# A change to a kernel

A Trainium2 kernel in raw Bass. Each change is traced through the code before it is run; then its result is given, and at the end why.

## The inputs

From the reference program:

~~~python
kernel_name = 'mk_adaln_d4_jaxref_r8_fcd7f0'
~~~

The reference program's inputs, by name, type and shape:

~~~text
L0_attn_hidden_states: float32 [2, 1024, 128]
L0_attn_W_in: float32 [512, 128]
L0_attn_conv_w: float32 [256, 1, 4]
L0_attn_conv_b: float32 [256]
L0_attn_W_x: float32 [40, 256]
L0_attn_W_dt: float32 [256, 8]
L0_attn_b_dt: float32 [256]
L0_attn_W_out: float32 [128, 256]
L0_attn_A_log: float32 [256, 16]
L0_attn_D: float32 [256]
L0_ffn_w_gate: float32 [352, 128]
L0_ffn_w_up: float32 [352, 128]
L0_ffn_w_down: float32 [128, 352]
L0_c: float32 [2, 128]
L0_wmod: float32 [128, 768]
L1_attn_W_q: float32 [128, 128]
L1_attn_b_q: float32 [128]
L1_attn_W_k: float32 [128, 128]
L1_attn_b_k: float32 [128]
L1_attn_W_v: float32 [128, 128]
L1_attn_b_v: float32 [128]
L1_attn_W_o: float32 [128, 128]
L1_attn_b_o: float32 [128]
L1_ffn_weight: float32 [128, 128]
L1_ffn_aux_weight1: float32 [128, 128]
L1_ffn_aux_weight2: float32 [128, 128]
L1_ffn_bias: float32 [128]
L1_c: float32 [2, 128]
L1_wmod: float32 [128, 768]
L2_attn_w_qkv: float32 [128, 384]
L2_attn_w_out: float32 [128, 128]
L2_ffn_gate_w: float32 [8, 128]
L2_ffn_wi_gate: float32 [8, 512, 128]
L2_ffn_wi_up: float32 [8, 512, 128]
L2_ffn_wo: float32 [8, 128, 512]
L2_c: float32 [2, 128]
L2_wmod: float32 [128, 768]
L3_attn_Wq: float32 [128, 128]
L3_attn_Wk: float32 [128, 128]
L3_attn_Wv: float32 [128, 128]
L3_attn_Wo: float32 [128, 128]
L3_attn_lambda_q1: float32 [8]
L3_attn_lambda_k1: float32 [8]
L3_attn_lambda_q2: float32 [8]
L3_attn_lambda_k2: float32 [8]
L3_attn_ln_w: float32 [16]
L3_attn_ln_b: float32 [16]
L3_ffn_gate_w: float32 [128, 8]
L3_ffn_w1: float32 [8, 128, 512]
L3_ffn_w2: float32 [8, 512, 128]
L3_c: float32 [2, 128]
L3_wmod: float32 [128, 768]
~~~

## The kernel

This version passes the check below. Parts that the changes do not touch are left out, as marked.

~~~python
from contextlib import ExitStack
import numpy as np
import concourse.bass as bass
from concourse import mybir
ALU = mybir.AluOpType
ACT = mybir.ActivationFunctionType
F32 = mybir.dt.float32
BF16 = mybir.dt.bfloat16
U32 = mybir.dt.uint32
I32 = mybir.dt.int32
AX_X = mybir.AxisListType.X
P = 128
D = 128
B, S = 2, 1024
NTOK = B * S
NT = NTOK // P
TPB = S // P
CH = 512
NCH = NTOK // CH
TPC = CH // P
CPB = S // CH
NL = 4
LN_EPS = 1e-5
DI, DS, DTR, KC = 256, 16, 8, 4
ET = DI // P
FI, FB = 352, 16
# ... lines 27 to 30 left out
NH, DH = 16, 8
L1_EPS = 1e-6
# ... lines 33 to 38 left out
NE, FE = 8, 512
# ... lines 40 to 48 left out
        self.sem, self.n = sem, 0
    def up(self):
        self.n += 1
        return self.sem, 1
    def now(self):
        return self.sem, self.n
# ... lines 55 to 57 left out
def _program(nc, A, out, top):
    def sem(name):
        return top.enter_context(nc.semaphore(name))
    def sb(name, shape, dt=F32, ctx=top):
        return ctx.enter_context(nc.sbuf_tensor("sb_" + name, shape, dt))
    pe, dv, ac, gp, sp = nc.tensor, nc.vector, nc.scalar, nc.gpsimd, nc.sync
    ps = top.enter_context(nc.psum_tensor("ps", [P, 8, CH], F32))
    x = sb("x", [P, NT, D])
    hT = sb("hT", [P, NTOK])
    xn = sb("xn", [P, NT, D])
    ident = sb("ident", [P, P])
    modF = sb("modF", [P, NL, 4, B])
    gate = sb("gate", [P, NL, 2, B, D])
# ... lines 71 to 73 left out
    meanvar = sb("meanvar", [P, NT, 2])
    half = sb("half", [P, NT])
    rstd = sb("rstd", [P, NT])
    w = {}
    late = ("w_f2_in", "w_f2_up", "w_f2_out", "c_f2_zero", "c_f2_iota", "c_f2_ids", "c_f2_block")
# ... lines 79 to 84 stand in the diff
    wguT = sb("f0_wguT", [P, 2, FI], ctx=f0_ctx)
# ... lines 86 to 90 left out
    ld = {}
# ... lines 92 to 98 left out
    v_step, a_step, g_step = Tally(sem("v_step")), Tally(sem("a_step")), Tally(sem("g_step"))
    ln_stat, ln_rstd, ln_xn = sem("ln_stat"), sem("ln_rstd"), sem("ln_xn")
    ln_tr, ln_hT = sem("ln_tr"), sem("ln_hT")
    x_new = sem("x_new")
    wo_gated, v_out, mixed = sem("wo_gated"), sem("v_out"), sem("mixed")
    moe_filled = sem("moe_filled")
    def measure(c):
        ts = range(c * TPC, (c + 1) * TPC)
        for t in ts:
            i = dv.bn_stats(stats[:, t, :], x[:, t, :])
        i.then_inc(*v_step.up())
        dv.wait_ge(*v_step.now())
        for t in ts:
            i = dv.bn_aggr(meanvar[:, t, :], stats[:, t, :])
# ... lines 113 to 131 stand in the diff
    def modulate(layer, part, nth):
        for c in range(NCH):
            b = c * CH // S
            ac.wait_ge(ln_tr, NCH * nth + c + 1)
            ac.activation(hT[:, c * CH:(c + 1) * CH], ps[:, c, :], ACT.Identity,
                          scale=modF[:, layer, part * 2 + 1, b:b + 1],
                          bias=modF[:, layer, part * 2, b:b + 1]).then_inc(ln_hT, 1)
    def features(e, nth, c):
        e.wait_ge(ln_hT, NCH * nth + c + 1)
# ... lines 141 to 144 left out
        blk = lambda a: a.rearrange("p (k i) -> p k i", i=FB)
        wide = lambda a: a.unsqueeze(2).to_broadcast([rows, nb, FB])
        dv.tensor_reduce(sc, blk(src), AX_X, ALU.max, apply_absolute_value=True).then_inc(*v_step.up())
# ... lines 148 to 181 left out
    gate_sign, gate_ready, f0_quant = sem("gate_sign"), sem("gate_ready"), sem("f0_quant")
# ... lines 183 to 194 left out
    def scalar_start():
# ... lines 196 to 204 left out
        ac.activation(mod0[:, 1].rearrange("p b d -> p (b d)"), ps[:, 3, B * D:], ACT.Identity, bias=1.0).then_inc(mod_act, 1)
        ac.wait_ge(mod_mm, MOD_ROWS)
        ac.activation(g_flat, g_ps, ACT.Copy).then_inc(mod_act, 1)
        ac.wait_ge(mod_act, ACT_GATE)
        ac.activation(g_ps, g_ps, ACT.Abs).then_inc(mod_act, 1)
# ... lines 210 to 216 stand in the diff
        gp.tensor_scalar(g_flat, g_flat, 0.0, 2.0, ALU.is_ge, ALU.mult).then_inc(gate_sign, 1)
        gp.wait_ge(gate_sign, 1)
        gp.tensor_scalar(g_flat, g_flat, -1.0, None, ALU.add).then_inc(gate_sign, 1)
    def tensor_start():
# ... lines 221 to 229 left out
        for i, (part, b) in enumerate([(3, 0), (3, 1), (4, 0), (4, 1)]):
# ... lines 231 to 233 left out
        rows = [(l, b, part) for l in range(NL) for part in (2, 5) for b in range(B)]
        for i, (l, b, part) in enumerate(rows):
# ... lines 236 to 238 left out
    def vector_start():
# ... lines 240 to 246 stand in the diff
            r = FKT[k % 3]
# ... lines 248 to 259 left out
    def layer0_mixer(ctx):
        wi, wx, wdt, wo = w["w_l0_in"], w["w_l0_x"], w["w_l0_dt"], w["w_l0_out"]
        vec, alog = w["w_l0_vec"], w["w_l0_alog"]
        xp = sb("xp", [P, ET, B, KC - 1 + S], ctx=ctx)
        gz = sb("gz", [P, ET, NTOK], ctx=ctx)
# ... lines 265 to 271 stand in the diff
        bc3 = sb("bc3", [3 * 2 * DS, NTOK], BF16, ctx=ctx)
        bcr = xn[:].rearrange("p t d -> p (t d)")[32:64, :]
# ... lines 274 to 284 left out
        brow, crow_mm, crow = sem("brow"), sem("crow_mm"), sem("crow")
# ... lines 286 to 293 left out
        NQ, LAG, NB_ = len(steps), 3, 3
        per_b, per_n = NQ // B, ET * CPB
# ... lines 296 to 447 left out
        def vector_scan():
# ... lines 449 to 457 left out
            for q in range(NQ + LAG):
# ... lines 459 to 474 left out
                if p >= 0 and p % per_b == per_b - 1:
# ... lines 476 to 482 left out
                    for e in range(ET):
                        dst = u[:, e, b * S:(b + 1) * S]
                        dv.wait_ge(y_step, YSTEP * b + e + 1)
# ... lines 486 to 491 stand in the diff
                        dv.wait_ge(y_mm, c + 1)
                        dv.tensor_tensor(xs, xs, ps[:, 3, :].rearrange("p (t d) -> p t d", t=TPC),
# ... lines 494 to 499 stand in the diff
            ac.activation(negA[:], alog[:], ACT.Exp).then_inc(negA_exp, 1)
            for k in range(ET * NCH, 2 * ET * NCH):
                e, c = divmod(k, NCH)
                ac.wait_ge(xz_mm, k + 1)
                ac.activation(gz[:, e - ET, c * CH:(c + 1) * CH], ps[:, k % 4, :], ACT.Relu).then_inc(xz_z, 1)
# ... lines 505 to 517 left out
            def decay(q):
                b, n, e, hf = steps[q]
                t0 = b * S + hf * CH
                ac.wait_ge(rows_step, ROWS * (b + 1))
                if q >= SL:
                    ac.wait_ge(scanned, q - SL + 1)
                ac.activation(dA[:, q % SL, :], dt[:, e, t0:t0 + CH], ACT.Exp,
                              scale=negA[:, e, n:n + 1]).then_inc(decayed, 1)
# ... lines 526 to 541 left out
        def gpsimd():
# ... lines 543 to 556 left out
            for q, (b, n, e, hf) in enumerate(steps):
# ... lines 558 to 560 left out
                if q >= SL:
# ... lines 562 to 567 stand in the diff
# ... lines 568 to 572 left out
# ... lines 573 to 578 stand in the diff
        tmp = sb("f0_tmp", [P, 2, G * FI], ctx=ctx)
        small = sb("f0_small", [P, 2, G * HB], ctx=ctx)
# ... lines 581 to 592 left out
# ... lines 593 to 605 stand in the diff
            dv.wait_ge(gate_ready, 1)
# ... lines 607 to 622 left out
            def hidden(t):
                g, j, z = t // G, t % G, t % 2
                dv.wait_ge(silu, t + 1)
                if g >= 2:
                    dv.wait_ge(h_tr, t - 2 * G + 1)
                dv.tensor_tensor(hh[:, g % 2, j, :], sg[:, z, :], ps[:, 2 + 2 * z, 0:FI], ALU.mult).then_inc(hid, 1)
            def x_add(g):
# ... lines 630 to 637 stand in the diff
            quantise_h(1)
            for g, (downs, ups) in enumerate(rounds):
                if g < NG:
                    flat = hh[:, g % 2].rearrange("p t n -> p (t n)")
                    dv.wait_ge(hid, (g + 1) * G)
# ... lines 643 to 651 left out
                for u_ in ups:
                    hidden(u_ * G + G - 1)
# ... lines 654 to 669 stand in the diff
            pe.wait_ge(*ld["ident"])
# ... lines 671 to 744 left out
# ... lines 745 to 754 stand in the diff
        kv = sb("l1_kv", [P, B, D], ctx=ctx)
# ... lines 756 to 901 stand in the diff
                dv.wait_ge(tanh, c + 1)
                dv.tensor_tensor(tc_, tc_, gate[:, 1, 1, b, :].unsqueeze(1).to_broadcast([P, TPC, D]),
# ... lines 904 to 915 stand in the diff
# ... lines 916 to 941 left out
    def project_scalar(mod_nth):
        for c in range(NCH):
            ac.wait_ge(ln_tr, NCH * mod_nth + c + 1)
            ac.activation(hT[:, c * CH:(c + 1) * CH], ps[:, c, :], ACT.Copy).then_inc(ln_hT, 1)
    def project_vector(nth, stage):
        for c in range(NCH):
# ... lines 948 to 955 stand in the diff
# ... lines 956 to 972 left out
        mp = sb("l2_mp", [HG * TPB, 2, 3, P], BF16, ctx=ctx)
        pT = sb("l2_pT", [P, 2, HG, CH], ctx=ctx)
# ... lines 975 to 981 stand in the diff
# ... lines 982 to 986 left out
# ... lines 987 to 993 stand in the diff
# ... lines 994 to 996 left out
        for splits, _ in turns:
# ... lines 998 to 1016 left out
            def outputs(s):
                done = 0
                if s + 2 < NSET:
                    yield ("stack", s + 2), s
                for qc in range(CPB):
                    n_kt = (qc + 1) * TPC
                    pending = None
                    for kt in range(n_kt):
                        q0 = max(qc * CH, kt * P)
                        width = (qc + 1) * CH - q0
                        for h in range(HG):
                            done += width / 2
                            yield ("score", s, qc, kt, h, q0, width), s + done / out_cost
                        if kt == 1 and s + qc > 0:
                            yield ("back", 2 * s + qc - 1), s + done / out_cost
                        if pending:
                            yield pending, s + done / out_cost
                            done += pending[4] * 2
                        pending = ("pv", s, qc, kt, width)
                        yield None, s + done / out_cost
                    yield pending, s + done / out_cost
                    yield ("copy", 2 * s + qc), s + done / out_cost
                yield None, None
# ... lines 1040 to 1063 left out
        def tensor():
# ... lines 1065 to 1084 left out
            for step in steps:
# ... lines 1086 to 1131 left out
                elif kind == "back":
                    u = s
                    pe.wait_ge(oT_copy, u + 1)
                    for t in range(TPC):
                        tt = pe.transpose(ps[:, 6 + u % 2, t * P:(t + 1) * P], oT[:, 0, t * P:(t + 1) * P], ident[:])
                    tt.then_inc(oT_tr, 1)
# ... lines 1138 to 1144 stand in the diff
                    c, j = units[u]
                    cs_ = slice(c * CH, (c + 1) * CH)
# ... lines 1147 to 1156 left out
            for step in steps:
# ... lines 1158 to 1167 left out
                elif kind == "copy":
# ... lines 1169 to 1171 left out
                        ac.wait_ge(oT_tr, u)
# ... lines 1173 to 1179 stand in the diff
            for i in range(2):
                dv.memset(ks[i][64:R + 3], 1.0).then_inc(const, 1)
            for b in range(B):
                dv.tensor_tensor(wog[:, b], wo[:], gate[:, 2, 0, b, :], ALU.mult).then_inc(wo_gated, 1)
            dv.wait_ge(ln_tr, NCH * 4)
# ... lines 1185 to 1245 left out
            for t in range(NT):
                dv.tensor_tensor(xn[:, t, :].rearrange("p (h e) -> p h e", h=NH), o[:, t, :, 0:DH],
# ... lines 1248 to 1254 stand in the diff
                    cs_ = slice(c * CH, (c + 1) * CH)
# ... lines 1256 to 1261 stand in the diff
                for j in range(2):
# ... lines 1263 to 1303 left out
    def layer3_mixer(ctx):
        wqkv, wo, vec, lamv, rope = w["w_l3_qkv"], w["w_l3_o"], w["w_l3_vec"], w["w_l3_lam"], w["c_l3_rope"]
        NQ = 2 * H3
# ... lines 1307 to 1314 left out
        wog = sb("l3_wog", [P, B, D], ctx=ctx)
# ... lines 1316 to 1320 left out
        qkv_mm, rope_out = sem("l3_qkvmm"), sem("l3_rope")
        prod_v, prod_g, sum_v, sum_g = sem("l3_prodv"), sem("l3_prodg"), sem("l3_sumv"), sem("l3_sumg")
# ... lines 1323 to 1329 stand in the diff
        counts = [0, 0]
# ... lines 1331 to 1348 left out
        def tensor():
            turn(6, 6)
            pe.wait_ge(*ld["rest"])
            for t in range(NT):
# ... lines 1353 to 1358 left out
                pe.matmul(ps[:, 5 + 2 * z, 0:D], hT[:, t * P:(t + 1) * P], wqkv[:, W1:W1 + D],
                          start=True, stop=True).then_inc(qkv_mm, 1)
            pe.wait_ge(wo_gated, WO + B)
            pe.wait_ge(rope_out, 3 * NT)
# ... lines 1363 to 1369 stand in the diff
            def softmax_exp(b):
                scf = sc[:, b * TPB:(b + 1) * TPB].rearrange("p t c n m -> p (t c n) m")
                ac.wait_ge(soft, SOFT * b + 2)
                ac.activation(scf, scf, ACT.Exp, scale=L3_SCORE).then_inc(exped, 1)
# ... lines 1374 to 1380 left out
            for b in range(B):
                ss = rms[:, b * TPB * H3:(b + 1) * TPB * H3]
                ac.wait_ge(ms, 3 * (b + 1))
# ... lines 1384 to 1390 stand in the diff
            dv.tensor_tensor(lp[:], lamv[:, 0], lamv[:, 1], ALU.mult).then_inc(*v_step.up())
# ... lines 1392 to 1478 left out
            for b in range(B):
# ... lines 1480 to 1483 left out
                dv.tensor_tensor(af(b), af(b), ss.unsqueeze(2).to_broadcast([P, n, E3]), ALU.mult).then_inc(*v_step.up())
                dv.wait_ge(*v_step.now())
                dv.wait_ge(lam_v, LAM)
                dv.tensor_tensor(af(b), af(b), lb[:, 0, :].unsqueeze(1).to_broadcast([P, n, E3]), ALU.mult).then_inc(*v_step.up())
                dv.wait_ge(*v_step.now())
# ... lines 1489 to 1495 stand in the diff
                gp.tensor_tensor(src[:, :, 0:2], src[:, :, 0:2], src[:, :, 2:4], ALU.add).then_inc(*g_step.up())
                gp.wait_ge(*g_step.now())
# ... lines 1498 to 1509 left out
            for t in range(NT):
# ... lines 1511 to 1514 left out
                gp.wait_ge(soft, SOFT * (t // TPB + 1))
                gp.wait_ge(v_out, V0 + NT)
                gp.wait_ge(sum_g, n - 1)
# ... lines 1518 to 1523 stand in the diff
# ... lines 1524 to 1535 left out
    def experts(ctx, l, gw, w_in, w_up, w_out, func, capacity, loads):
        nth = l - 2
        stage = 2 * l + 1
# ... lines 1539 to 1542 left out
        rows = sb(tag + "rows", [P, 2, NT, D], ctx=ctx)
# ... lines 1544 to 1561 left out
        blk = sb(tag + "blk", [P, 4, NE], ctx=ctx)
# ... lines 1563 to 1578 left out
        HT = NT // 2
        r0 = 3 * nth
# ... lines 1581 to 1733 left out
        def tensor_routing():
# ... lines 1735 to 1748 left out
            for k in range(2):
                for hf in range(2):
                    pe.wait_ge(rt_hot, 6 * nth + 3 * k + 2 + hf)
                    for t in range(hf * HT, (hf + 1) * HT):
                        i = pe.matmul(ps[:, 5, 0:2 * NBLK], at_off[k][:, t, :], at_blk[:, k, t].rearrange("p a b -> p (a b)"),
# ... lines 1754 to 1760 stand in the diff
            for c in range(NCH):
                ac.wait_ge(rows_tr, NCH * nth + c + 1)
                ac.activation(rows[:, 0, c * TPC:(c + 1) * TPC, :], ps[:, c, :].rearrange("p (t d) -> p t d", d=D),
                              ACT.Copy).then_inc(rows_out, 1)
# ... lines 1765 to 1869 left out
        def rows_back(e, k):
            for j in range(NBUF):
                e.wait_ge(s_out[j], (nth + 1) * NBLK // NBUF * 16)
            for c in range(NCH):
                t0, t1 = c * TPC, (c + 1) * TPC
                e.dma_start(rows[:, k, t0:t1, :], ysum[k * NTOK + t0 * P:k * NTOK + t1 * P, :]
                            .rearrange("(t p) d -> p t d", p=P)).then_inc(y_back[c], 16)
        def gpsimd_sums():
            for c in range(2):
# ... lines 1879 to 1884 stand in the diff
                ts = slice(c * TPC, (c + 1) * TPC)
                y0, y1 = rows[:, 0, ts, :], rows[:, 1, ts, :]
# ... lines 1887 to 1892 left out
                dv.tensor_tensor(y0, y0, gate[:, l, 1, b, :].unsqueeze(1).to_broadcast([P, TPC, D]),
                                 ALU.mult).then_inc(*v_step.up())
# ... lines 1895 to 1906 stand in the diff
        gpsimd_tables()
# ... lines 1908 to 1933 left out
        ts = slice(c * TPC, (c + 1) * TPC)
# ... lines 1935 to 1940 left out
def laid_out(inp):
# ... lines 1942 to 1954 left out
    out["w_l0_out"] = tile(T(inp["L0_attn_W_out"]))
# ... lines 1956 to 1966 left out
    out["w_f0_dn"] = np.ascontiguousarray(inp["L0_ffn_w_down"])
# ... lines 1968 to 1975 stand in the diff
    out["c_l1_decr"] = np.tile(dec, (P, 1))
    out["c_l1_blk"] = np.kron(np.eye(NH), np.ones((DH, DH))).astype(f)
    out["w_l1_ffn"] = np.ascontiguousarray(np.stack([inp["L1_ffn_weight"].T, inp["L1_ffn_aux_weight1"],
                                                     inp["L1_ffn_aux_weight2"]], 1))
    wq, wk, wv = np.split(inp["L2_attn_w_qkv"], 3, 1)
# ... lines 1981 to 2034 left out
~~~

## The check

Each version is built for the chip and then run in the instruction-level simulator with its race detector on. The run must end, and the outputs must be finite and agree with the reference within bounds. A version can fail by a data race, a semaphore race, a deadlock, NaN or inf, wrong values, a read of memory that it has not written, or a refusal by the build. The simulator fills memory that was never written with NaN and refuses most reads of bytes that still belong to an earlier tile.

## Change 1, to the kernel above

~~~diff
--- before.py
+++ after.py
@@ -79,6 +79,8 @@
     for name in A:
         if name[:2] in ("w_", "c_") and name.split("_")[1] not in ("mod", "f3") and name not in late:
             w[name] = sb("s" + name, list(A[name].shape), A[name].dtype)
+    l1_rows3 = sb("l1_rows3", [96, 4 * D], BF16)
+    l1_sel3 = sb("l1_sel3", [96, P], BF16)
     f0_ctx = ExitStack()
     f0_tmp = sb("f0w_tmp", [P, 2, FI], ctx=f0_ctx)
     f0_small = sb("f0w_small", [P, 2, HB], ctx=f0_ctx)
@@ -113,19 +115,30 @@
         i.then_inc(ln_stat, 1)
     def x_ready(e, stage):
         e.wait_ge(ln_stat, NCH * (stage + 1))
-    def deviations(stage):
-        x_ready(gp, stage)
-        gp.tensor_scalar(rstd[:], meanvar[:, :, 1], LN_EPS, None, ALU.add).then_inc(*g_step.up())
+    def deviations(stage, c):
+        ts = slice(c * TPC, (c + 1) * TPC)
+        gp.wait_ge(ln_stat, NCH * stage + c + 1)
+        gp.tensor_scalar(rstd[:, ts], meanvar[:, ts, 1], LN_EPS, None, ALU.add).then_inc(*g_step.up())
         gp.wait_ge(*g_step.now())
-        gp.tensor_tensor(rstd[:], rstd[:], half[:], ALU.pow).then_inc(ln_rstd, 1)
-    def normalise(stage):
-        dv.wait_ge(ln_rstd, stage + 1)
-        for t in range(NT):
-            dv.tensor_scalar(xn[:, t, :], x[:, t, :], meanvar[:, t, 0:1], rstd[:, t:t + 1],
-                             ALU.subtract, ALU.mult).then_inc(ln_xn, 1)
+        gp.tensor_tensor(rstd[:, ts], rstd[:, ts], half[:, ts], ALU.pow).then_inc(ln_rstd, 1)
+    def normalise(stage, c):
+        dv.wait_ge(ln_rstd, NCH * stage + c + 1)
+        for t in range(c * TPC, (c + 1) * TPC):
+            i = dv.tensor_scalar(xn[:, t, :], x[:, t, :], meanvar[:, t, 0:1], rstd[:, t:t + 1],
+                                 ALU.subtract, ALU.mult)
+        i.then_inc(ln_xn, 1)
+    def close_chunk(stage, c):
+        dv.wait_ge(x_new, NCH * stage + c + 1)
+        measure(c)
+        if c > 0:
+            normalise(stage + 1, c - 1)
+        if c == NCH - 1:
+            normalise(stage + 1, c)
+    def normalised(e, stage, c):
+        e.wait_ge(ln_xn, NCH * stage + c + 1)
     def turn(stage, nth):
         for c in range(NCH):
-            pe.wait_ge(ln_xn, NT * stage + (c + 1) * TPC)
+            normalised(pe, stage, c)
             for t in range(TPC):
                 i = pe.transpose(ps[:, c, t * P:(t + 1) * P], xn[:, c * TPC + t, :], ident[:])
             i.then_inc(ln_tr, 1)
@@ -210,7 +223,8 @@
     def gpsimd_start():
         gp.memset(half[:], -0.5).then_inc(*g_step.up())
         gp.wait_ge(*g_step.now())
-        deviations(0)
+        for c in range(NCH):
+            deviations(0, c)
         gp.wait_ge(a_step.sem, 1)
         gp.tensor_copy(silb[:], silc[:].unsqueeze(3).to_broadcast([P, NL, B, P])).then_inc(mod_silb, 1)
         gp.wait_ge(mod_act, ACT_GATE)
@@ -240,7 +254,8 @@
         dv.wait_ge(*ld["x"])
         for c in range(NCH):
             measure(c)
-        normalise(0)
+        for c in range(NCH):
+            normalise(0, c)
         wgu, wdn = w["w_f0_gu"], w["w_f0_dn"]
         dv.wait_ge(*ld["f0"])
         for k in range(6):
@@ -265,7 +280,7 @@
         u = sb("u", [P, ET, NTOK], ctx=ctx)
         dt = sb("dt", [P, ET, NTOK], ctx=ctx)
         dtu = sb("dtu", [P, ET, NTOK], ctx=ctx)
-        dtr = sb("dtr", [DTR, NTOK], ctx=ctx)
+        dtr = xn[:].rearrange("p t d -> p (t d)")[0:DTR, :]
         negA = sb("negA", [P, ET, DS], ctx=ctx)
         skip = sb("skip", [P, ET, P], ctx=ctx)
         wog = sb("wog", [P, B, ET, D], ctx=ctx)
@@ -486,6 +501,9 @@
                         dv.tensor_tensor(dst, dst, gz[:, e, b * S:(b + 1) * S], ALU.mult).then_inc(y_step, 1)
                         dv.wait_ge(y_step, YSTEP * b + ET + 2 * e + 1)
                         dv.tensor_scalar(dst, dst, 0.0, 1.0, ALU.max, ALU.min).then_inc(y_step, 1)
+                    if b == B - 1:
+                        for c in range(b * CPB):
+                            normalise(1, c)
                     for hf in range(CPB):
                         c = b * CPB + hf
                         xs = x[:, c * TPC:(c + 1) * TPC, :]
@@ -494,6 +512,8 @@
                                          ALU.add).then_inc(x_new, 1)
                         dv.wait_ge(x_new, c + 1)
                         measure(c)
+            for c in range((B - 1) * CPB, NCH):
+                normalise(1, c)
         def scalar():
             modulate(0, 0, 0)
             ac.wait_ge(*ld["l0"])
@@ -562,6 +582,11 @@
                     gp.wait_ge(acc, q - SL + 1)
                 gp.tensor_tensor(gs[:, q % SL, :], hs[:, q % SL, :], cs[:, k % 2, hf * CH:(hf + 1) * CH],
                                  ALU.mult).then_inc(times_c, 1)
+                if q % per_b == 16 and b > 0:
+                    for c in range((b - 1) * CPB, b * CPB):
+                        deviations(1, c)
+            for c in range((B - 1) * CPB, NCH):
+                deviations(1, c)
         dv.wait_ge(mod_mm, MOD_ROWS)
         ac.wait_ge(mod_mm, MOD_ROWS)
         gp.wait_ge(mod_mm, MOD_ROWS)
@@ -573,6 +598,35 @@
         gpsimd()
     with ExitStack() as ctx:
         layer0_mixer(ctx)
+    l1_wog = w["w_l0_in"][:, 0:B * D].rearrange("p (b d) -> p b d", b=B)
+    l1_bog = w["w_l0_in"][:, B * D:2 * B * D].rearrange("p (b d) -> p b d", b=B)
+    l1_w123 = w["w_l0_out"][:, 0, :]
+    l1_const = sem("l1_const")
+    ROWS3 = 2 * B + 1
+    def gpsimd_layer1_constants():
+        rows, wo = w["w_l1_rows"], w["w_l1_o"]
+        gp.wait_ge(*ld["rest"])
+        gp.wait_ge(gate_ready, 1)
+        for b in range(B):
+            gp.tensor_tensor(l1_wog[:, b], wo[:], gate[:, 1, 0, b, :], ALU.mult).then_inc(l1_const, 1)
+            gp.tensor_tensor(l1_bog[:, b], rows[:, 2 * D:3 * D], gate[:, 1, 0, b, :], ALU.mult).then_inc(l1_const, 1)
+        gp.memset(l1_sel3[:], 0.0).then_inc(*g_step.up())
+        gp.tensor_copy(l1_rows3[:], rows[0:96]).then_inc(*g_step.up())
+        gp.wait_ge(*g_step.now())
+        gp.wait_ge(l1_const, 2 * B)
+        for r0 in (0, 32, 64):
+            gp.memset(l1_sel3[r0:r0 + 1, :], 1.0)
+        for r0, rest in ((32, 1), (64, 2)):
+            part, exact = l1_rows3[r0:r0 + 32], rows[r0:r0 + 32]
+            for _ in range(rest):
+                gp.tensor_tensor(exact, exact, part, ALU.subtract).then_inc(*g_step.up())
+                gp.wait_ge(*g_step.now())
+                i = gp.tensor_copy(part, exact)
+                if (r0, _) != (64, 1):
+                    i.then_inc(*g_step.up())
+                    gp.wait_ge(*g_step.now())
+        i.then_inc(l1_const, 1)
+        gp.wait_ge(l1_const, ROWS3)
     def layer0_ffn(ctx):
         G = TPC
         NG = NT // G
@@ -593,13 +647,12 @@
         def vector_modulate():
             hg = hm[:, 0:G, :]
             bc = lambda k: mod0[:, k, 0, :].unsqueeze(1).to_broadcast([P, G, D])
-            dv.wait_ge(ln_xn, NT + G)
+            normalised(dv, 1, 0)
             dv.wait_ge(mod_act, ACT_MOD0)
             dv.tensor_tensor(hg, xn[:, 0:G, :], bc(1), ALU.mult).then_inc(*v_step.up())
             dv.wait_ge(*v_step.now())
             dv.tensor_tensor(hg, hg, bc(0), ALU.add).then_inc(*v_step.up())
         def vector():
-            normalise(1)
             dv.wait_ge(wt_tr, 1)
             dv.tensor_copy(wguT[:], ps[:, 5:7, 0:FI]).then_inc(wt, 1)
             dv.wait_ge(wt_tr, 2)
@@ -630,8 +683,7 @@
                 xs = x[:, g * G:(g + 1) * G, :]
                 dv.wait_ge(down_mm, (g + 1) * G)
                 dv.tensor_tensor(xs, xs, ps[:, 6 + g % 2, :].rearrange("p (t d) -> p t d", t=G), ALU.add).then_inc(x_new, 1)
-                dv.wait_ge(x_new, NCH + g + 1)
-                measure(g)
+                close_chunk(1, g)
             quantise_h(0)
             for t in range(G):
                 hidden(t)
@@ -654,16 +706,18 @@
                 if g + 2 < NG:
                     quantise_h(g + 2)
         def gpsimd():
-            deviations(1)
             for g in range(1, NG):
                 b = g * G // TPB
                 hg = hm[:, g * G:(g + 1) * G, :]
                 bc = lambda k: mod0[:, k, b, :].unsqueeze(1).to_broadcast([P, G, D])
-                gp.wait_ge(ln_xn, NT + (g + 1) * G)
+                normalised(gp, 1, g)
                 gp.wait_ge(mod_act, ACT_MOD0)
                 gp.tensor_tensor(hg, xn[:, g * G:(g + 1) * G, :], bc(1), ALU.mult).then_inc(*g_step.up())
                 gp.wait_ge(*g_step.now())
                 gp.tensor_tensor(hg, hg, bc(0), ALU.add).then_inc(hm_ready, 1)
+            gpsimd_layer1_constants()
+            for c in range(NCH):
+                deviations(2, c)
         def tensor():
             x_ready(pe, 1)
             pe.wait_ge(f0_quant, 7)
@@ -745,10 +799,15 @@
     with ExitStack() as ctx:
         layer0_ffn(ctx)
     f0_ctx.close()
+    l1_w_mm, l1_w_out = sem("l1_wmm"), sem("l1_wout")
+    def bias_row(bank, part, repeat):
+        n = part.stop - part.start
+        pe.matmul(ps[:, bank, :].rearrange("p (r n) -> p r n", r=repeat), l1_sel3[:],
+                  l1_rows3[:, part].unsqueeze(1).to_broadcast([96, repeat, n]), start=True, stop=False)
     def layer1_mixer(ctx):
-        wq, wkv, wo = w["w_l1_q"], w["w_l1_kv"], w["w_l1_o"]
-        brow, bq = w["w_l1_rows"], w["w_l1_bq"]
+        wq, wkv, wf, bq = w["w_l1_q"], w["w_l1_kv"], w["w_l1_ffn"], w["w_l1_bq"]
         decc, decr, blk = w["c_l1_decc"], w["c_l1_decr"], w["c_l1_blk"]
+        w12T = sb("l1_w12T", [P, D], ctx=ctx)
         qf = sb("l1_qf", [P, NTOK], ctx=ctx)
         kf = sb("l1_kf", [P, NT, D], ctx=ctx)
         v = sb("l1_v", [P, NT, D + 1], ctx=ctx)
@@ -756,146 +815,213 @@
         kd = sb("l1_kd", [P, B, D], ctx=ctx)
         rden = sb("l1_rden", [P, NTOK], ctx=ctx)
         oT = sb("l1_oT", [P, NTOK], ctx=ctx)
-        wog = sb("l1_wog", [P, B, D], ctx=ctx)
-        bog = sb("l1_bog", [1, B, D], ctx=ctx)
-        ones = sb("l1_ones", [1, P], ctx=ctx)
         eps = sb("l1_eps", [P, 1], ctx=ctx)
-        const = sem("l1_const")
-        qkv_mm, q_relu, qf_ready = sem("l1_qkvmm"), sem("l1_qrelu"), sem("l1_qf")
-        k_out = sem("l1_kout")
-        state_mm, state_out, rden_step = sem("l1_state"), sem("l1_stateout"), sem("l1_rden")
-        o_mm = sem("l1_omm")
-        KD = 2 * B
+        dec_set, x_bias = sem("l1_dec"), sem("l1_xbias")
+        q_mm, kv_mm, q_relu, qf_ready = sem("l1_qmm"), sem("l1_kvmm"), sem("l1_qrelu"), sem("l1_qf")
+        k_out, state_mm, state_out = sem("l1_kout"), sem("l1_state"), sem("l1_stateout")
+        num_mm, rden_step, o_ready, o_mm = sem("l1_num"), sem("l1_rden"), sem("l1_o"), sem("l1_omm")
+        RD = CPB + 1
+        pairs = NT // 2
         def tensor():
-            turn(2, 1)
-            pe.wait_ge(*ld["rest"])
-            for c in range(NCH):
+            def turn_chunk(c):
+                normalised(pe, 2, c)
+                for t in range(TPC):
+                    i = pe.transpose(ps[:, c, t * P:(t + 1) * P], xn[:, c * TPC + t, :], ident[:])
+                i.then_inc(ln_tr, 1)
+            def queries(c):
                 features(pe, 1, c)
-                pe.matmul(ps[:, 4 + c, :], wq[:], hT[:, c * CH:(c + 1) * CH], start=True, stop=True).then_inc(qkv_mm, 1)
-            pe.wait_ge(const, 3)
-            for t in range(NT):
-                bank = t % 4
-                if t >= 4:
-                    pe.wait_ge(k_out, t - 3)
-                    pe.wait_ge(v_out, t - 3)
-                pe.matmul(ps[:, bank, 0:2 * D], hT[:, t * P:(t + 1) * P], wkv[:], start=True, stop=False)
-                pe.matmul(ps[:, bank, 0:2 * D], ones[:], brow[0:1, 0:2 * D], start=False, stop=True).then_inc(qkv_mm, 1)
-            pe.wait_ge(q_relu, NCH)
-            for b in range(B):
-                bank = 4 + b
-                pe.wait_ge(k_out, (b + 1) * TPB)
-                pe.wait_ge(v_out, (b + 1) * TPB)
+                if c >= 2:
+                    pe.wait_ge(q_relu, c - 1)
+                pe.matmul(ps[:, 4 + c % 2, :], wq[:], hT[:, c * CH:(c + 1) * CH], start=True, stop=True).then_inc(q_mm, 1)
+            def keys_values(c):
+                for p in range(c * TPC // 2, (c + 1) * TPC // 2):
+                    bank = 6 + p % 2
+                    if p >= 2:
+                        pe.wait_ge(k_out, p - 1)
+                        pe.wait_ge(v_out, p - 1)
+                    bias_row(bank, slice(0, 2 * D), 2)
+                    for i in range(2):
+                        t = 2 * p + i
+                        m = pe.matmul(ps[:, bank, i * 2 * D:(i + 1) * 2 * D], hT[:, t * P:(t + 1) * P], wkv[:],
+                                      start=False, stop=i == 1)
+                    m.then_inc(kv_mm, 1)
+            def state(b):
+                pe.wait_ge(k_out, (b + 1) * pairs // B)
+                pe.wait_ge(v_out, (b + 1) * pairs // B)
+                pe.wait_ge(dec_set, 3)
                 for j in range(TPB):
                     t = b * TPB + j
-                    i = pe.matmul(ps[:, bank, 0:D + 1], kf[:, t, :], v[:, t, :], start=j == 0, stop=j == TPB - 1)
+                    i = pe.matmul(ps[:, b, 0:D + 1], kf[:, t, :], v[:, t, :], start=j == 0, stop=j == TPB - 1)
                 i.then_inc(state_mm, 1)
-            pe.wait_ge(state_out, KD)
-            for c in range(NCH):
+            def quotients(c):
                 b = c * CH // S
+                pe.wait_ge(state_out, 2 * (b + 1))
                 pe.wait_ge(qf_ready, c + 1)
-                pe.matmul(ps[:, c, :], kd[:, b], qf[:, c * CH:(c + 1) * CH], start=True, stop=True)
-                pe.matmul(ps[:, 4 + c, :], kv[:, b], qf[:, c * CH:(c + 1) * CH], start=True, stop=True).then_inc(state_mm, 1)
-            pe.wait_ge(wo_gated, 2 * B)
-            for c in range(NCH):
+                if c >= 2:
+                    pe.wait_ge(rden_step, b * RD)
+                    pe.wait_ge(o_ready, c - 1)
+                pe.matmul(ps[:, 2 + c % 2, :], kd[:, b], qf[:, c * CH:(c + 1) * CH], start=True, stop=True)
+                pe.matmul(ps[:, 4 + c % 2, :], kv[:, b], qf[:, c * CH:(c + 1) * CH], start=True, stop=True).then_inc(num_mm, 1)
+            def outputs(c):
                 b = c * CH // S
-                pe.wait_ge(state_out, KD + c + 1)
+                pe.wait_ge(o_ready, c + 1)
+                if c >= 2:
+                    pe.wait_ge(x_new, 2 * NCH + c - 1)
                 for j in range(TPC):
                     t = c * TPC + j
-                    pe.matmul(ps[:, c, j * P:(j + 1) * P], oT[:, t * P:(t + 1) * P], wog[:, b], start=True, stop=False)
-                    i = pe.matmul(ps[:, c, j * P:(j + 1) * P], ones[:], bog[:, b], start=False, stop=True)
+                    i = pe.matmul(ps[:, 6 + c % 2, j * P:(j + 1) * P], oT[:, t * P:(t + 1) * P], l1_wog[:, b],
+                                  start=True, stop=True)
                 i.then_inc(o_mm, 1)
+            pe.wait_ge(*ld["rest"])
+            pe.wait_ge(l1_const, ROWS3)
+            pe.matmul(ps[:, 7, 0:D], wf[:, 1, :], wf[:, 0, :], start=True, stop=True).then_inc(l1_w_mm, 1)
+            turn_chunk(0)
+            queries(0)
+            pe.wait_ge(l1_w_out, 1)
+            pe.matmul(ps[:, 7, 0:D], w12T[:], wf[:, 2, :], start=True, stop=True).then_inc(l1_w_mm, 1)
+            pe.wait_ge(l1_w_out, 2)
+            keys_values(0)
+            turn_chunk(1)
+            queries(1)
+            keys_values(1)
+            turn_chunk(2)
+            state(0)
+            queries(2)
+            keys_values(2)
+            turn_chunk(3)
+            queries(3)
+            keys_values(3)
+            pe.wait_ge(q_relu, NCH)
+            quotients(0)
+            quotients(1)
+            state(1)
+            pe.wait_ge(v_out, pairs)
+            outputs(0)
+            outputs(1)
+            quotients(2)
+            quotients(3)
+            outputs(2)
+            outputs(3)
         def scalar():
-            x_ready(ac, 2)
+            def modulate_chunk(c):
+                b = c * CH // S
+                ac.wait_ge(ln_tr, NCH + c + 1)
+                ac.activation(hT[:, c * CH:(c + 1) * CH], ps[:, c, :], ACT.Identity,
+                              scale=modF[:, 1, 1, b:b + 1], bias=modF[:, 1, 0, b:b + 1]).then_inc(ln_hT, 1)
+            def queries(c):
+                ac.wait_ge(q_mm, c + 1)
+                ac.activation(qf[:, c * CH:(c + 1) * CH], ps[:, 4 + c % 2, :], ACT.Relu, bias=bq[:, 0:1]).then_inc(q_relu, 1)
+            def keys(c):
+                for p in range(c * TPC // 2, (c + 1) * TPC // 2):
+                    ac.wait_ge(kv_mm, p + 1)
+                    ac.activation(kf[:, 2 * p:2 * p + 2, :], ps[:, 6 + p % 2, :].rearrange("p (t n) -> p t n", t=2)[:, :, 0:D],
+                                  ACT.Relu).then_inc(k_out, 1)
+            def reciprocals(b):
+                for c in range(b * CPB, (b + 1) * CPB):
+                    ac.wait_ge(num_mm, c + 1)
+                    ac.activation(rden[:, c * CH:(c + 1) * CH], ps[:, 2 + c % 2, :], ACT.Ln,
+                                  bias=eps[:, 0:1]).then_inc(rden_step, 1)
+                ac.wait_ge(rden_step, b * RD + CPB)
+                part = rden[:, b * S:(b + 1) * S]
+                ac.activation(part, part, ACT.Exp, scale=-1.0).then_inc(rden_step, 1)
             ac.wait_ge(*ld["rest"])
-            modulate(1, 0, 1)
-            for c in range(NCH):
-                ac.wait_ge(qkv_mm, c + 1)
-                ac.activation(qf[:, c * CH:(c + 1) * CH], ps[:, 4 + c, :], ACT.Relu, bias=bq[:, 0:1]).then_inc(q_relu, 1)
-            for t in range(NT):
-                ac.wait_ge(qkv_mm, NCH + t + 1)
-                ac.activation(kf[:, t, :], ps[:, t % 4, 0:D], ACT.Relu, scale=decc[:, t % TPB:t % TPB + 1]).then_inc(k_out, 1)
-            ac.wait_ge(const, 3)
-            for c in range(NCH):
-                ac.wait_ge(state_mm, B + c + 1)
-                ac.activation(rden[:, c * CH:(c + 1) * CH], ps[:, c, :], ACT.Ln, bias=eps[:, 0:1]).then_inc(rden_step, 1)
-            ac.wait_ge(rden_step, NCH)
-            ac.activation(rden[:], rden[:], ACT.Exp, scale=-1.0).then_inc(rden_step, 1)
+            ac.wait_ge(l1_w_mm, 1)
+            ac.activation(w12T[:], ps[:, 7, 0:D], ACT.Copy).then_inc(l1_w_out, 1)
+            modulate_chunk(0)
+            queries(0)
+            ac.wait_ge(l1_w_mm, 2)
+            ac.activation(l1_w123[:], ps[:, 7, 0:D], ACT.Copy).then_inc(l1_w_out, 1)
+            keys(0)
+            for c in range(1, NCH):
+                modulate_chunk(c)
+                queries(c)
+                keys(c)
+            ac.wait_ge(dec_set, 3)
+            reciprocals(0)
+            reciprocals(1)
         def vector():
-            normalise(2)
             dv.wait_ge(*ld["rest"])
-            dv.memset(ones[:], 1.0).then_inc(const, 1)
-            dv.memset(v[:, :, D:D + 1], 1.0).then_inc(const, 1)
-            dv.memset(eps[:], L1_EPS).then_inc(const, 1)
             for b in range(B):
-                dv.tensor_tensor(wog[:, b], wo[:], gate[:, 1, 0, b, :], ALU.mult).then_inc(wo_gated, 1)
-                dv.tensor_tensor(bog[:, b], brow[0:1, 2 * D:3 * D], gate[0:1, 1, 0, b, :], ALU.mult).then_inc(wo_gated, 1)
-            for t in range(NT):
-                dv.wait_ge(k_out, t + 1)
-                dv.tensor_copy(v[:, t, 0:D], ps[:, t % 4, D:2 * D]).then_inc(v_out, 1)
-            for b in range(B):
-                bank = 4 + b
+                dv.tensor_copy(v[:, b * TPB:(b + 1) * TPB, D], decc[:]).then_inc(dec_set, 1)
+            dv.memset(eps[:], L1_EPS).then_inc(dec_set, 1)
+            def values(p):
+                t0 = 2 * p % TPB
+                dv.wait_ge(kv_mm, p + 1)
+                dv.tensor_tensor(v[:, 2 * p:2 * p + 2, 0:D], ps[:, 6 + p % 2, :].rearrange("p (t n) -> p t n", t=2)[:, :, D:],
+                                 decc[:, t0:t0 + 2].unsqueeze(2).to_broadcast([P, 2, D]), ALU.mult).then_inc(v_out, 1)
+            def state(b):
                 dv.wait_ge(state_mm, b + 1)
-                dv.tensor_tensor(kv[:, b], ps[:, bank, 0:D], blk[:], ALU.mult).then_inc(state_out, 1)
-                dv.tensor_scalar(kd[:, b], blk[:], ps[:, bank, D:D + 1], None, ALU.mult).then_inc(state_out, 1)
-            dv.wait_ge(rden_step, NCH + 1)
-            for c in range(NCH):
-                dv.tensor_tensor(oT[:, c * CH:(c + 1) * CH], rden[:, c * CH:(c + 1) * CH], ps[:, 4 + c, :],
-                                 ALU.mult).then_inc(state_out, 1)
-            for c in range(NCH):
-                xs = x[:, c * TPC:(c + 1) * TPC, :]
-                dv.wait_ge(o_mm, c + 1)
-                dv.tensor_tensor(xs, xs, ps[:, c, :].rearrange("p (t d) -> p t d", t=TPC), ALU.add).then_inc(x_new, 1)
-                dv.wait_ge(x_new, 2 * NCH + c + 1)
-                measure(c)
+                dv.tensor_tensor(kv[:, b], ps[:, b, 0:D], blk[:], ALU.mult).then_inc(state_out, 1)
+                dv.tensor_scalar(kd[:, b], blk[:], ps[:, b, D:D + 1], None, ALU.mult).then_inc(state_out, 1)
+            def outputs(b):
+                dv.wait_ge(rden_step, (b + 1) * RD)
+                for c in range(b * CPB, (b + 1) * CPB):
+                    dv.wait_ge(num_mm, c + 1)
+                    dv.tensor_tensor(oT[:, c * CH:(c + 1) * CH], rden[:, c * CH:(c + 1) * CH], ps[:, 4 + c % 2, :],
+                                     ALU.mult).then_inc(o_ready, 1)
+            def close(b):
+                dv.wait_ge(x_bias, b + 1)
+                for c in range(b * CPB, (b + 1) * CPB):
+                    xs = x[:, c * TPC:(c + 1) * TPC, :]
+                    dv.wait_ge(o_mm, c + 1)
+                    dv.tensor_tensor(xs, xs, ps[:, 6 + c % 2, :].rearrange("p (t d) -> p t d", t=TPC), ALU.add).then_inc(x_new, 1)
+                    close_chunk(2, c)
+            for p in range(pairs // B):
+                values(p)
+            state(0)
+            for p in range(pairs // B, pairs):
+                values(p)
+            state(1)
+            outputs(0)
+            close(0)
+            outputs(1)
+            close(1)
         def gpsimd():
-            deviations(2)
             gp.wait_ge(*ld["rest"])
-            for c in range(NCH):
+            def decay(c):
                 o = c * CH % S
                 part = qf[:, c * CH:(c + 1) * CH]
                 gp.wait_ge(q_relu, c + 1)
                 gp.tensor_tensor(part, part, decr[:, o:o + CH], ALU.mult).then_inc(qf_ready, 1)
+            for b in range(B):
+                for c in range(b * CPB, (b + 1) * CPB):
+                    decay(c)
+                xs = x[:, b * TPB:(b + 1) * TPB, :]
+                normalised(gp, 2, (b + 1) * CPB - 1)
+                gp.tensor_tensor(xs, xs, l1_bog[:, b, :].unsqueeze(1).to_broadcast([P, TPB, D]), ALU.add).then_inc(x_bias, 1)
+            for c in range(NCH):
+                deviations(3, c)
         tensor()
         scalar()
         vector()
         gpsimd()
     def layer1_ffn(ctx):
-        wf, brow = w["w_l1_ffn"], w["w_l1_rows"]
-        w12T = sb("l1_w12T", [P, D], ctx=ctx)
-        w123 = sb("l1_w123", [P, D], ctx=ctx)
-        ones = sb("l1f_ones", [1, P], ctx=ctx)
         th = sb("l1_th", [P, NT, D], ctx=ctx)
-        w_mm, w_out = sem("l1f_wmm"), sem("l1f_wout")
         mm, tanh = sem("l1f_mm"), sem("l1f_tanh")
-        W12, W123 = 2, 3
         def tensor():
-            x_ready(pe, 3)
-            pe.matmul(ps[:, 4, 0:D], wf[:, 1, :], wf[:, 0, :], start=True, stop=True).then_inc(w_mm, 1)
-            pe.wait_ge(w_out, W12)
-            pe.matmul(ps[:, 4, 0:D], w12T[:], wf[:, 2, :], start=True, stop=True).then_inc(w_mm, 1)
-            turn(3, 2)
-            pe.wait_ge(w_out, W123)
             for c in range(NCH):
+                pe.wait_ge(x_new, 2 * NCH + c + 1)
+                bias_row(4 + c, slice(3 * D, 4 * D), TPC)
+                normalised(pe, 3, c)
+                for t in range(TPC):
+                    i = pe.transpose(ps[:, c, t * P:(t + 1) * P], xn[:, c * TPC + t, :], ident[:])
+                i.then_inc(ln_tr, 1)
                 features(pe, 2, c)
                 for j in range(TPC):
                     t = c * TPC + j
-                    pe.matmul(ps[:, 4 + c, j * P:(j + 1) * P], hT[:, t * P:(t + 1) * P], w123[:], start=True, stop=False)
-                    i = pe.matmul(ps[:, 4 + c, j * P:(j + 1) * P], ones[:], brow[0:1, 3 * D:4 * D], start=False, stop=True)
+                    i = pe.matmul(ps[:, 4 + c, j * P:(j + 1) * P], hT[:, t * P:(t + 1) * P], l1_w123[:],
+                                  start=False, stop=j == TPC - 1)
                 i.then_inc(mm, 1)
         def scalar():
-            x_ready(ac, 3)
-            modulate(1, 1, 2)
             for c in range(NCH):
+                b = c * CH // S
+                ac.wait_ge(ln_tr, 2 * NCH + c + 1)
+                ac.activation(hT[:, c * CH:(c + 1) * CH], ps[:, c, :], ACT.Identity,
+                              scale=modF[:, 1, 3, b:b + 1], bias=modF[:, 1, 2, b:b + 1]).then_inc(ln_hT, 1)
                 ac.wait_ge(mm, c + 1)
                 ac.activation(th[:, c * TPC:(c + 1) * TPC, :], ps[:, 4 + c, :].rearrange("p (t d) -> p t d", t=TPC),
                               ACT.Tanh).then_inc(tanh, 1)
         def vector():
-            dv.wait_ge(w_mm, 1)
-            dv.memset(ones[:], 1.0).then_inc(w_out, 1)
-            dv.tensor_copy(w12T[:], ps[:, 4, 0:D]).then_inc(w_out, 1)
-            dv.wait_ge(w_mm, 2)
-            dv.tensor_copy(w123[:], ps[:, 4, 0:D]).then_inc(w_out, 1)
-            normalise(3)
             for c in range(NCH):
                 b = c * CH // S
                 tc_, xs = th[:, c * TPC:(c + 1) * TPC, :], x[:, c * TPC:(c + 1) * TPC, :]
@@ -904,12 +1030,12 @@
                                  ALU.mult).then_inc(*v_step.up())
                 dv.wait_ge(*v_step.now())
                 dv.tensor_tensor(xs, xs, tc_, ALU.add).then_inc(x_new, 1)
-                dv.wait_ge(x_new, 3 * NCH + c + 1)
-                measure(c)
+                close_chunk(3, c)
         tensor()
         scalar()
         vector()
-        deviations(3)
+        for c in range(NCH):
+            deviations(4, c)
     def load_late(stage, groups):
         x_ready(sp, stage)
         for grp, names in groups:
@@ -948,8 +1074,7 @@
             xs = x[:, c * TPC:(c + 1) * TPC, :]
             dv.wait_ge(proj_mm, NCH * nth + c + 1)
             dv.tensor_tensor(xs, xs, ps[:, 4 + c, :].rearrange("p (t d) -> p t d", t=TPC), ALU.add).then_inc(x_new, 1)
-            dv.wait_ge(x_new, NCH * stage + c + 1)
-            measure(c)
+            close_chunk(stage, c)
     def layer2_mixer(ctx):
         wqk, wv, wo = w["w_l2_qk"], w["w_l2_v"], w["w_l2_o"]
         rope = w["c_l2_rope"]
@@ -975,7 +1100,7 @@
         oT = sb("l2_oT", [P, 1, CH], ctx=ctx)
         o = sb("l2_o", [P, NT, NH, DH + 1], ctx=ctx)
         rd = sb("l2_rd", [P, NT, NH], ctx=ctx)
-        wog = sb("l2_wog", [P, B, D], ctx=ctx)
+        wog = w["w_l0_in"][:, 0:B * D].rearrange("p (b d) -> p b d", b=B)
         spill = A["spill"]
         const = sem("l2_const")
         qkv_mm, rot_out, part, rest_g, rest_v = (sem("l2_qkvmm"), sem("l2_rot"), sem("l2_part"), sem("l2_restg"),
@@ -987,7 +1112,7 @@
         sc_mm, exped, pv_mm = sem("l2_scmm"), sem("l2_exp"), sem("l2_pv")
         oT_copy, oT_tr, o_out = sem("l2_oT"), sem("l2_oTtr"), sem("l2_o")
         CONST, STACKED, MAXROW, SPILLED, MX, MP = 4, 12 * 16, 3 * 16, 6 * 16, 3, 8
-        V0, WO = NT, 2 * B
+        V0, WO = NT // 2, 0
         PER_S = sum((qc + 1) * TPC for qc in range(CPB))
         units = [(c, j) for c in range(NCH) for j in range(2)]
         turns = [([(k - 1 - i, i) for i in (2, 1, 0) if 0 <= k - 1 - i < len(units)], k if k < len(units) else None)
@@ -1138,7 +1263,6 @@
             pe.wait_ge(wo_gated, WO + B)
             project_tensor(0, 4, wog, [(c + 1) * TPC for c in range(NCH)])
         def scalar():
-            x_ready(ac, 4)
             modulate(2, 0, 3)
             for splits, _ in turns:
                 for u, i in splits:
@@ -1173,7 +1297,6 @@
                     ac.activation(oT[:, 0, :], ps[:, 6 + u % 2, :], ACT.Copy).then_inc(oT_copy, 1)
             project_scalar(4)
         def vector():
-            normalise(4)
             dv.wait_ge(*ld["rest"])
             dv.memset(vh[:, :, :, DH:DH + 1], 1.0).then_inc(const, 1)
             dv.memset(v[:, NT * NH * VR:], 0.0).then_inc(const, 1)
@@ -1248,7 +1371,6 @@
                                  rd[:, t, :].unsqueeze(2).to_broadcast([P, NH, DH]), ALU.mult).then_inc(mixed, 1)
             project_vector(0, 4)
         def gpsimd():
-            deviations(4)
             for splits, _ in turns:
                 for u, i in splits:
                     c, j = units[u]
@@ -1256,6 +1378,8 @@
                     if i < 2 and j == 0:
                         gp.wait_ge(part, part_at[u, i])
                         gp.tensor_tensor(raw[j][:, cs_], raw[j][:, cs_], parts[:, j, i, cs_], ALU.subtract).then_inc(rest_g, 1)
+            for c in range(NCH):
+                deviations(5, c)
         def sync():
             def spill_parts(b):
                 sp.wait_ge(part, part_at[2 * CPB * (b + 1) - 1, 2])
@@ -1323,7 +1447,7 @@
         soft, exped = sem("l3_soft"), sem("l3_exp")
         ms, rms_out = sem("l3_ms"), sem("l3_rms")
         LAM, SOFT = 4, 7
-        V0, WO = NT + NCH, 3 * B
+        V0, WO = NT // 2 + NCH, B
         score_pool = lambda t, c: c == 1 and t % 6 != 5
         weigh_pool = lambda t: t % 5 in (1, 3)
         at = {}
@@ -1363,7 +1487,6 @@
             pe.wait_ge(v_out, V0 + NT)
             project_tensor(1, 7, wog, [NT + c * CH // S + 1 for c in range(NCH)])
         def scalar():
-            x_ready(ac, 6)
             modulate(3, 0, 6)
             ac.wait_ge(lam_v, 1)
             ac.activation(lam[:, 0:2], lam[:, 0:2], ACT.Exp).then_inc(exped, 1)
@@ -1384,7 +1507,6 @@
                 ac.activation(ss, ss, ACT.Sqrt).then_inc(rms_out, 1)
             project_scalar(7)
         def vector():
-            normalise(6)
             dv.wait_ge(*ld["rest"])
             for b in range(B):
                 dv.tensor_tensor(wog[:, b], wo[:], gate[:, 3, 0, b, :], ALU.mult).then_inc(wo_gated, 1)
@@ -1489,7 +1611,6 @@
                 dv.tensor_tensor(xf(b), af(b), lb[:, 1, :].unsqueeze(1).to_broadcast([P, n, E3]), ALU.add).then_inc(mixed, 1)
             project_vector(1, 6)
         def gpsimd():
-            deviations(6)
             def pool_sums(src, dst):
                 gp.tensor_tensor(src[:, :, 0:4], src[:, :, 0:4], src[:, :, 4:8], ALU.add).then_inc(*g_step.up())
                 gp.wait_ge(*g_step.now())
@@ -1518,6 +1639,8 @@
                 gp.tensor_tensor(pz, w_, v_, ALU.mult).then_inc(prod_g, 1)
                 gp.wait_ge(prod_g, n)
                 pool_sums(pz.rearrange("p n e m -> p (n e) m"), a[:, t].rearrange("p n e -> p (n e)"))
+            for c in range(NCH):
+                deviations(7, c)
         tensor()
         scalar()
         vector()
@@ -1754,7 +1877,6 @@
                                       start=k + t == 0, stop=k == 1 and t == NT - 1)
             i.then_inc(rt_mm, 1)
         def scalar_routing():
-            x_ready(ac, stage)
             modulate(l, 1, mod_nth)
             ac.wait_ge(*lg_at[0])
             ac.activation(lg[:], lg[:], ACT.Exp).then_inc(rt_exp, 1)
@@ -1879,6 +2001,9 @@
                 ts = slice(c * TPC, (c + 1) * TPC)
                 gp.wait_ge(y_back[c], 32 * (nth + 1))
                 gp.tensor_tensor(rows[:, 0, ts, :], rows[:, 0, ts, :], rows[:, 1, ts, :], ALU.add).then_inc(y_sum, 1)
+            if l + 1 < NL:
+                for c in range(NCH):
+                    deviations(stage + 1, c)
         def vector_sums():
             for c in range(NCH):
                 b = c * CH // S
@@ -1895,12 +2020,9 @@
                 dv.wait_ge(*v_step.now())
                 dv.tensor_tensor(x[:, ts, :], x[:, ts, :], y0, ALU.add).then_inc(x_new, 1)
                 if l + 1 < NL:
-                    dv.wait_ge(x_new, NCH * stage + c + 1)
-                    measure(c)
+                    close_chunk(stage, c)
         lg_at = []
         x_ready(sp, stage)
-        deviations(stage)
-        normalise(stage)
         vector_router()
         vector_slots()
         vector_tables()
@@ -1968,8 +2090,8 @@
     out["w_l1_q"] = T(inp["L1_attn_W_q"])
     out["w_l1_kv"] = np.ascontiguousarray(np.concatenate([inp["L1_attn_W_k"].T, inp["L1_attn_W_v"].T], 1))
     out["w_l1_o"] = T(inp["L1_attn_W_o"])
-    out["w_l1_rows"] = np.concatenate([inp["L1_attn_b_k"], inp["L1_attn_b_v"], inp["L1_attn_b_o"],
-                                       inp["L1_ffn_bias"]]).reshape(1, -1)
+    out["w_l1_rows"] = np.tile(np.concatenate([inp["L1_attn_b_k"], inp["L1_attn_b_v"], inp["L1_attn_b_o"],
+                                               inp["L1_ffn_bias"]]), (P, 1))
     out["w_l1_bq"] = inp["L1_attn_b_q"].reshape(P, 1)
     dec = np.exp(-np.arange(S, dtype=f) / f(S)).astype(f)
     out["c_l1_decc"] = np.ascontiguousarray(dec.reshape(TPB, P).T)
~~~

### Trace

1. The diff, hunk by hunk.
- New SBUF `l1_rows3` and `l1_sel3`, both [96, ...] BF16.
- `deviations`/`normalise` go per chunk; `ln_rstd` and `ln_xn` now count NCH per stage; `close_chunk` and `normalised` are new.
- Start code loops over chunks. `dtr` becomes rows 0:8 of `xn`.
- The layer-0 scan calls `normalise(1, c)`, and gpsimd calls `deviations(1, c)` at `q % per_b == 16`.
- `gpsimd_layer1_constants` is new, with `l1_wog`/`l1_bog` over `w_l0_in` and `l1_w123` over `w_l0_out`.
- Layer-0 FFN uses `close_chunk(1, g)` and gpsimd `deviations(2, c)`.
- Layer-1 mixer is rewritten: banks 0-7, K/V in pairs in banks 6 and 7, `x_bias`.
- Layer-1 FFN takes its bias through `bias_row`.
- Layers 2 and 3 and the experts lose their leading `x_ready`/`deviations`/`normalise`; `V0` and `WO` change.
- `w_l1_rows` is tiled to P rows.

2. Does the aliased `dtr` collide with `normalise(1, c)`? With `xn` flattened, column = token. The early call at `b == B - 1` writes chunks 0 and 1, columns 0..1023, which belong to batch 0; `bcr` and `dtr` for batch 1 hold columns 1024 and up. Chunks 2 and 3 follow after the scan. Batch 0's dt feeds `decay`, then the scan that the vector engine has already finished. The lines that write `dtr` are left out. No collision shows.

3. Does the scan deadlock on `ln_rstd`? `per_b` = 16*2*2 = 64. GpSimd at q=80 waits `ln_stat` 5 and 6, raised by the vector engine's `measure` in iteration 66 (p=63). Before that the vector engine needs `times_c` only for earlier q, already issued. `normalise(1, 0)` waits `ln_rstd` 5, given at q=80, and runs after p=127. It closes.

4. FFN chain. `close_chunk(1, 1)` runs `normalise(2, 0)`, waiting `ln_rstd` 9. GpSimd raises it after its hm loop and the constants; those wait for `ln_xn` 8, `ld["rest"]` and `gate_ready`, none of which depends on `x_add`. No cycle.

5. Constants. The residual split: rows 32:64 subtract once; rows 64:96 twice, with `g_step` waits between, and the last copy raises `l1_const` to 5 = ROWS3. `l1_bog` has read `rows` before the subtraction (`gp.wait_ge(l1_const, 2 * B)`). The one-row memsets of `l1_sel3` carry no increment, but each Q7 core takes its instructions in turn and the later copy completes only when all eight are done. `bias_row` has shapes [P,2,256] and [P,4,128], one bank each, start=True over the whole bank. This closes.

6. Start of the layer-1 `tensor()`. Its first lines are `pe.wait_ge(*ld["rest"])`, `pe.wait_ge(l1_const, ROWS3)`, then `pe.matmul(ps[:, 7, 0:D], wf[:, 1, :], wf[:, 0, :], start=True, ...)`. Who last read bank 7? The FFN's `x_add(g)` reads `ps[:, 6 + g % 2, :]`: g=0 bank 6, g=1 bank 7, g=2 bank 6, g=3 bank 7. For g=3 it waits `down_mm` 16, then adds bank 7 into x.
Is that read ordered before the new matmul? `l1_const` comes from GpSimd, whose predecessors are `normalised(gp, 1, 3)` (layer-0 mixer output), the DMA and `gate_ready`; none lies after `x_add(3)`. The following wait, `normalised(pe, 2, 0)` in `turn_chunk(0)`, comes after the matmul, and even it follows only `close_chunk(1, 1)`. The old code began with `turn(2, 1)`, waiting for `ln_xn` of stage 2, which came after every `x_add`.
So PE may finish the g=3 down matmuls, raising `down_mm` to 16, and at once overwrite columns 0..127 of bank 7 while VectorE reads all 512. The end of the FFN's `tensor()` is left out; a wait there on `x_new` 8 would order it, but no printed line does. PE write against VectorE read of one bank is unordered.

7. K/V evacuation in layer 1. `keys_values` fills bank 6 + p % 2 and raises `kv_mm` to p+1. ScalarE: `ac.wait_ge(kv_mm, p + 1)`, then reads `ps[:, 6 + p % 2, :]` columns 0:D of each half. VectorE's `values(p)`: `dv.wait_ge(kv_mm, p + 1)`, then reads columns D: of the same halves.
Is anything between the two reads? For p=0 both are released by `kv_mm` 1; for p=3 by `kv_mm` 4 in bank 7; for p=7 by `kv_mm` 8. The deleted version had `dv.wait_ge(k_out, t + 1)` before the copy, so VectorE read after ScalarE. That wait is gone. The Trainium skill's PSUM page states that two engines on one bank and quadrant at once raise a collision, ScalarE read with VectorE read included, disjoint columns too. Both reads span 128 partitions of one bank. This lies wholly in printed lines: a bank conflict for every p, as nothing orders its two reads.

8. Rest of the layer-1 mixer. `quotients(2)` reuses banks 2 and 4 after `rden_step` 3 and `o_ready` 1; `outputs(2)` reuses bank 6 after `x_new` 9. `state(b)` uses banks 0 and 1 after `features` for those chunks. `close(0)` reaches `normalise(3, 0)`, needing `deviations(3, 0)`, which needs `x_bias` 2, hence `q_relu` 4, raised earlier on ScalarE. No cycle.
The gpsimd x bias waits `ln_xn` for its batch, so `normalise(2)` has read x.

9. Counts. Layer-1 `v_out` now totals 8, so V0 = NT//2 and NT//2 + NCH agree. Layer 1 no longer raises `wo_gated`, so WO = 0 and then B agree. Layer 2's `wog` reuses `l1_wog`'s bytes after VectorE has waited `o_mm` 4, so PE has read them.

10. Weighing. Step 7 needs no hidden line: equal waits release two engines onto one bank. Step 6 is met earlier, and its wait is lost unless a hidden line supplies it. Both are unordered accesses to PSUM, one of which can also lose values, but the detector should speak first. Values, space and deadlock checks gave nothing. The forecast is a data race or PSUM bank conflict at the start of layer 1.

Verdict before the run: it fails with a data race (chance of passing: 5 in 100).

### Result

The version failed with a data race.

~~~text
PsumBankConflict: PSUM bank conflict (core 0): DVE READ(ps) and the earlier PE WRITE(ps) both use PSUM bank 7, partitions 0-31, and nothing orders them: the earlier instruction is PE instruction #606 and engine DVE is only synchronized with PE instructions through #605.
Prior Instruction I-4531 :  PE Matmult wait:S[l1_const]>=5 out=[dt.float32@ps_set+3584:[[4096, 128], [1, 128]]] in=[dt.float32@sb_sw_l1_ffn_set:[[384, 128], [1, 128]], dt.float32@sb_sw_l1_ffn_set+128:[[384, 128], [1, 128]]] start_tensor_calc=True stop_tensor_calc=True tile_size=(128, 128) tile_position=(0, 0)  update:S[l1_wmm]++1
Current Instruction I-3996 : DVE TensorTensor wait:S[f0_down]>=16 out=[dt.float32@sb_x_set+1536:[[2048, 128], [1, 512]]] in=[dt.float32@sb_x_set+1536:[[2048, 128], [1, 512]], dt.float32@ps_set+3584:[[4096, 128], [1, 512]]] op=AluOpType.add  update:S[x_new]++1
~~~

## Trying a fix

Step 6 found this fault: PE #606 writes bank 7 after `l1_const` 5, while DVE's `x_add(3)`, released by `f0_down` 16, still reads it. PE must wait for `x_new` 8. Step 7's unordered ScalarE and VectorE reads are mended too, through `k_out`.

~~~diff
--- before.py
+++ after.py
@@ -875,4 +875,5 @@
             pe.wait_ge(*ld["rest"])
             pe.wait_ge(l1_const, ROWS3)
+            pe.wait_ge(x_new, 2 * NCH)
             pe.matmul(ps[:, 7, 0:D], wf[:, 1, :], wf[:, 0, :], start=True, stop=True).then_inc(l1_w_mm, 1)
             turn_chunk(0)
@@ -947,5 +948,5 @@
             def values(p):
                 t0 = 2 * p % TPB
-                dv.wait_ge(kv_mm, p + 1)
+                dv.wait_ge(k_out, p + 1)
                 dv.tensor_tensor(v[:, 2 * p:2 * p + 2, 0:D], ps[:, 6 + p % 2, :].rearrange("p (t n) -> p t n", t=2)[:, :, D:],
                                  decc[:, t0:t0 + 2].unsqueeze(2).to_broadcast([P, 2, D]), ALU.mult).then_inc(v_out, 1)
~~~

`x_new` reaches 8 only after the FFN's last bank-7 read, and that add does not depend on layer 1, so no cycle forms. It also orders ScalarE's first layer-1 write behind the FFN. `k_out` p + 1 implies `kv_mm` p + 1 and separates the two reads of each pair; ScalarE's `keys` wait on nothing from `values`. The remaining risk is a later fault that this early stop hid, in left-out lines or reused SBUF. Chance of passing: 82 in 100.

The patched version passed the check.

The pass bears out the wait on `x_new` 8, which cures the fault; the patched version was not run on a chip. It gives up overlap: `turn_chunk(0)`, in bank 0, now waits for `x_add(3)` too. The `k_out` edit was not tested alone. "does not depend on layer 1" is too wide: `close_chunk(1, 1)`, which VectorE runs before `x_add(3)`, waits for `ln_rstd` 9, and GpSimd raises that only after `gpsimd_layer1_constants`. Those constants wait on nothing in the layer-1 mixer, so there is still no cycle. "wait on nothing from `values`" is false: for p of 2 or more, PE waits for `v_out` p - 1 before it fills the pair whose `kv_mm` releases `keys`. That count comes from an earlier pair, so this closes no cycle either.

## Why change 1 failed

A write to a PSUM bank must be ordered against another engine's read of it, and `l1_const` follows no `x_add`. Before the change, `turn(2, 1)` opened the phase, and its wait for stage 2 of `ln_xn` followed them all.

A chip is exposed too (not run): the Trainium skill's PSUM page says a PE write overlapping a VectorE read of one bank and quadrant collides. By the code, a matmul that finishes before the read also replaces columns 0..127 before they are added to x.

The trace in hindsight. The forecast was right. Step 6 decided it, with the right bank, matmul and read. It rested on the left-out end of the FFN's `tensor()`; the result shows no ordering wait there.

Step 7's second conflict, ScalarE and VectorE both released by `kv_mm` p + 1, was not reached, since the check stopped earlier. The patched version lacks it, because `values` waits for `k_out`, but no run showed it as a failure.

Step 10 put step 7 on firmer ground yet named the start of layer 1, which was met first. Recounting gives `l1_const` 4 + 1 = 5, q = 80, `ln_rstd` 9, `x_new` 9 and V0 8. Steps 2 and 3 lean on left-out lines.

To carry over. When a change drops or moves a wait before PE work, or puts new PE work ahead of it, list the PSUM banks that the PE work writes and the other engines' earlier accesses to them. Check that each such access is ordered before the first matmul or transpose into its bank.
